# A change to a kernel

A Trainium2 kernel in raw Bass. Each change is traced through the code before it is run; then its result is given, and at the end why.

## The inputs

From the reference program:

~~~python
kernel_name = 'mk_hybrid_d1_jaxref_r4_5c62de'
~~~

The reference program's inputs, by name, type and shape:

~~~text
L0_attn_a_x: float32 [4, 512, 512]
L0_attn_a_gamma: float32 [512]
L0_attn_a_beta: float32 [512]
L0_attn_a_W1: float32 [128, 512]
L0_attn_a_b1: float32 [128]
L0_attn_a_W2: float32 [64, 128]
L0_attn_a_b2: float32 [64]
L0_attn_a_W3: float32 [1, 64]
L0_attn_a_b3: float32 [1]
L0_attn_a_Wqkv: float32 [192, 512]
L0_attn_a_bqkv: float32 [192]
L0_attn_a_Wout: float32 [512, 64]
L0_attn_a_bout: float32 [512]
L0_attn_b_W_attn: float32 [512, 1536]
L0_attn_b_W_proj: float32 [512, 512]
L0_attn_b_lambda_q1: float32 [512]
L0_attn_b_lambda_k1: float32 [512]
L0_attn_b_lambda_q2: float32 [512]
L0_attn_b_lambda_k2: float32 [512]
L0_ffn_w_gate_up: float32 [4096, 512]
L0_ffn_w_down: float32 [512, 2048]
~~~

## The kernel

This version passes the check below. Parts that the changes do not touch are left out, as marked.

~~~python
from collections import Counter
from contextlib import ExitStack
import concourse.bass as bass
from concourse import mybir
ALU = mybir.AluOpType
ACT = mybir.ActivationFunctionType
AX = mybir.AxisListType
F32 = mybir.dt.float32
F32R = mybir.dt.float32r
BF16 = mybir.dt.bfloat16
F16 = mybir.dt.float16
P = 128
B, S, D = 4, 512, 512
NT = S // P
ND = D // P
# ... lines 16 to 18 left out
HB, HDB = 16, 16
INTER = 2048
NI = INTER // P
# ... lines 22 to 33 left out
    def wait_ge(self, sem, value):
        if value > self.seen.get(sem.name, 0):
            self.engine.wait_ge(sem, value)
            self.seen[sem.name] = value
class Chain:
    def __init__(self, queue, sem):
        self.queue, self.sem, self.count = queue, sem, 0
# ... lines 41 to 57 left out
        k.pool, k.sp = Queue(nc.gpsimd), Queue(nc.sync)
        queues = (k.pe, k.dve, k.act, k.pool, k.sp)
        def signal(name):
            return ctx.enter_context(nc.semaphore(name))
        def sb(mem, name, shape, dt=F32):
            return mem.enter_context(nc.sbuf_tensor(name, shape, dt))
        k.flag, k.sb = signal, sb
# ... lines 65 to 86 left out
        for queue in queues:
# ... lines 88 to 102 left out
        for queue in queues:
            queue.wait_ge(a.x_added, B * NT)
        x_added = feed_forward(k, "ffn1", None)
        load_root(k)
        for queue in queues:
            queue.wait_ge(x_added, NT * UNITS_F)
        x_added = attention_b(k)
        load_root(k)
        for queue in queues:
# ... lines 112 to 133 left out
CHUNK = 16
# ... lines 135 to 148 left out
    order = [step for part in FIRST for step in (("project", 0, part), ("split_w2",))[:1 + (part == "turn1")]]
    order.append(("act_row", 0, 1))
    rounds, behind = [], []
# ... lines 152 to 175 left out
    order = [("own_keys", n) for n in range(KEYS_AHEAD)] + [("values", 0)] + [("turn", 0, t) for t in range(NT)]
    side, weighted, places = [], [], []
# ... lines 178 to 185 left out
    def place():
        while places and ("scores", places[0][1], CHUNK - 1, 1) not in order[-3:]:
            order.append(places.pop(0))
# ... lines 189 to 222 left out
    steps = []
# ... lines 224 to 233 left out
    sb, signal = k.sb, k.flag
# ... lines 235 to 245 left out
    a.x_added = signal("x_added_a")
# ... lines 247 to 249 left out
    sb, signal = k.sb, k.flag
# ... lines 251 to 294 left out
    p.ln_var_made, p.ln_sd_made, p.x_shift_made, p.y_made, p.z_made, p.x_plus_y = (
        signal(n) for n in ("ln_var_made", "ln_sd_made", "x_shift_made", "y_made", "z_made", "x_plus_y"))
    p.z_turned, p.xn_made, p.h_done, p.words_made, p.row_bias_made = (
        signal(n) for n in ("z_turned", "xn_made", "h_done", "words_made", "row_bias_made"))
    p.largest_made, p.largest_turned, p.largest_spread, p.scale_made, p.parts_made = (
        signal(n) for n in ("largest_made", "largest_turned", "largest_spread", "scale_made", "parts_made"))
# ... lines 301 to 303 left out
        signal(n) for n in ("qk_done", "qk_hi_made", "qk_split", "v_done", "v_made"))
    p.act_row_made, p.w2_split = signal("act_row_made"), signal("w2_split")
    p.pair_in_made, p.pair_out, p.mid_made, p.mid_read = (
        signal(n) for n in ("pair_in_made", "pair_out", "mid_made", "mid_read"))
# ... lines 308 to 313 left out
def pairs(k, p, a):
    nc, d, ps, x = k.nc, k.d, k.ps, k.x
    pe, dve, act, pool, sp, chain = k.pe, k.dve, k.act, k.pool, k.sp, k.dve_chain
# ... lines 317 to 352 left out
        queue = nc.scalar if t % 2 else nc.sync
# ... lines 354 to 581 left out
    def scalar(kind, *at):
# ... lines 583 to 637 left out
        elif kind == "pair":
            tile, r = at
            act.wait_ge(p.small, p.small_all)
            for g in range(2):
                n = 32 * tile + 2 * r + g
                bank = 2 * (n % 2)
# ... lines 644 to 692 left out
def attention_a(k, p, a, mem, nth):
    nc, ps, x = k.nc, k.ps, k.x
    pe, dve, act, pool, sp, chain = k.pe, k.dve, k.act, k.pool, k.sp, k.dve_chain
    sb, signal = k.sb, k.flag
    N_EX, N_KEYS = 16, 28
    EXP_BANKS, OUT_BANK, SIDE_BANK = (4, 5), 6, 7
# ... lines 699 to 713 left out
        signal(n) for n in ("edges_made", "own_keys_made", "v_aug_made", "mask_turned", "mask_t_made"))
    scores_done, maxes_made, maxes_turned, max_t_made = (
        signal(n) for n in ("scores_done", "maxes_made", "maxes_turned", "max_t_made"))
    exp_in, ex_made, weighted_done, ao_t_made = (
        signal(n) for n in ("exp_in", "ex_made", "weighted_done", "ao_t_made"))
    sums_turned, ao_made, ao_turned, feat_made, out_done = (
        signal(n) for n in ("sums_turned", "ao_made", "ao_turned", "feat_made", "out_done"))
# ... lines 721 to 723 left out
    for step in nth:
        if step[0] not in ("turn", "place", "divide", "feature", "project_a"):
            continue
        bank = SIDE_BANK
        if step[0] in ("divide", "feature", "project_a") and step[1] == B - 1:
            bank, users = (SIDE_BANK, *EXP_BANKS)[users % 3], users + 1
        side_bank[step], side_before[step] = bank, last.get(bank)
        last[bank] = step
    def side_free(step):
        before = side_before[step]
# ... lines 734 to 783 left out
    def tensor(kind, *at):
        step = (kind, *at)
        if kind == "turn":
            b, t = at
            side_free(step)
            bank = ps[:, SIDE_BANK, 0:S // 2].bitcast(BF16)
# ... lines 790 to 881 left out
    def vector(kind, *at):
# ... lines 883 to 889 left out
        elif kind == "divide":
            b, t = at
            sums = ps[:, side_bank[step], 0:2 * P].rearrange("p (u c r) -> p u c r", u=2, r=32)
# ... lines 893 to 902 left out
        elif kind == "project_a":
            b, t = at
            dve.wait_ge(out_done, nth[step])
            nc.vector.tensor_tensor(x[:, NT * b + t, :], x[:, NT * b + t, :], ps[:, side_bank[step], :],
                                    ALU.add).then_inc(a.x_added, 1)
            dve.wait_ge(a.x_added, nth[step])
            x_statistics(k, NT * b + t)
    def scalar(kind, *at):
        step = (kind, *at)
        if kind == "turn":
# ... lines 913 to 915 left out
            nc.scalar.activation(mask_t[:, b % 2, t, :], ps[:, SIDE_BANK, 0:S // 2].bitcast(BF16),
                                 ACT.Copy).then_inc(mask_t_made, 1)
# ... lines 918 to 938 left out
        elif kind == "weighted" and at[1:] == (1, GROUPS - 1, 1):
# ... lines 940 to 943 left out
            nc.scalar.activation(ao_t[:, c % 3, :], ps[:, OUT_BANK, :], ACT.Copy).then_inc(ao_t_made, 1)
        elif kind == "feature":
            b, t = at
            act.wait_ge(ao_turned, nth[step])
            nc.scalar.activation(ao_feat[0:KA, t % 2, :], ps[0:KA, side_bank[step], 0:P],
                                 ACT.Copy).then_inc(feat_made, 1)
    def gpsimd(kind, *at):
# ... lines 951 to 959 left out
        elif kind == "own_keys":
# ... lines 961 to 966 left out
            if n >= N_KEYS:
                before, h_before = divmod(n - N_KEYS, CHUNK)
                pool.wait_ge(exp_in, nth_exp(before, 1, h_before, 1) + 1)
            nc.gpsimd.tensor_scalar(own_keys(n), a.ks[:, c // 2, c % 2, :], a.own_step[:, h:h + 1], None,
                                    ALU.mult).then_inc(own_keys_made, 1)
            own_keys_so_far[0] = n + 1
    own_keys_so_far = [0]
    def v_aug_so_far(n):
        before = list(nth)[:list(nth).index(("own_keys", n))]
        return 4 * sum(step[0] == "values" for step in before)
    def sync(kind, *at):
        if kind == "place":
            c, = at
            sp.wait_ge(max_t_made, c + 1)
            sp.wait_ge(scores_done, 2 * CHUNK * (c + 1))
# ... lines 982 to 986 left out
        values = values.rearrange("p w t h e -> p (w t) h e")
    return values.rearrange("p t (u g c) e -> p (t u) g c e", u=2, c=4)[:, :, g]
OC = 2
CHUNKS = NI // OC
PAIRS = B // 2
# ... lines 992 to 999 stand in the diff
    def wait_ge(self, sem, value):
# ... lines 1001 to 1038 stand in the diff
    pe, dve, act, pool, sp = (Since(queue, k.ffn_before) for queue in (k.pe, k.dve, k.act, k.pool, k.sp))
    WU = ND * 2 * OC * P
    out_dram = d["out"].rearrange("b (t p) n -> b p t n", p=P)
    def signal(part):
# ... lines 1043 to 1049 stand in the diff
    difference_made, operand_hi, lo_by_dve, lo_by_pool = (
# ... lines 1051 to 1058 stand in the diff
        signal(n) for n in ("inner_high_made", "inner_low_made", "in_hi_made", "in_made", "down_done"))
    with ExitStack() as mem:
        raw_up = k.sb(mem, name + "_raw_up", [P, 2, ND, 2, P])
        raw_down = k.sb(mem, name + "_raw_down", [P, 2, D])
        sums = k.sb(mem, name + "_sums", [P, 4, 2, P])
        a_hi = k.sb(mem, name + "_a_hi", [P, 2, 7, 2, P], F32R)
        a_lo = k.sb(mem, name + "_a_lo", [P, 2, 7, 2, P], F32R)
        d_hi = k.sb(mem, name + "_d_hi", [P, 2, OC, D], F32R)
        d_lo = k.sb(mem, name + "_d_lo", [P, 2, OC, D], F32R)
        z = k.sb(mem, name + "_z", [P, NT, D])
# ... lines 1069 to 1100 stand in the diff
                queue.wait_ge(lo_by_dve, len(of_dve) * p + of_dve.index(n) + 1)
        def wait_for_turned(queue, b, halves):
# ... lines 1103 to 1116 stand in the diff
                b, f = at
                pe.wait_ge(z_made, b + 1)
                if b:
                    pe.wait_ge(by_dve if f % 2 else by_act, 2 * b + f // 2 if b > 1 else f // 2 + 1)
                for t in range(NT):
                    i = nc.tensor.transpose(ps[:, turn_bank(b, f), t * P:t * P + P], z[:, t, f * P:f * P + P],
                                            k.ident[:, :])
# ... lines 1124 to 1169 stand in the diff
                    pe.wait_ge(by_dve if t % 2 else by_act, 2 * B)
                n = 0
                for i_part, w_part in ((in_hi, d_hi), (in_lo, d_hi), (in_hi, d_lo)):
                    for o in range(OC):
                        i = nc.tensor.matmul(ps[:, bank, :], i_part[:, b, o, t * P:t * P + P], w_part[:, w, o, :],
                                             start=n == 0, stop=n == 3 * OC - 1)
                        n += 1
                i.then_inc(down_done, 1)
        def vector(kind, *at):
            if kind == "norm":
                b, = at
                dve.wait_ge(z_turned, ND * b)
                if b == 2:
                    operands_made(dve, 0)
                for t in range(NT):
                    n = NT * b + t
                    i = nc.vector.tensor_scalar(z[:, t, :], x[:, n, :], k.x_mv[:, n, 0:1], k.x_rs[:, n:n + 1],
                                                ALU.subtract, ALU.mult)
                i.then_inc(z_made, 1)
            elif kind == "turned" and at[1] % 2:
                b, f = at
                dve.wait_ge(z_turned, ND * b + f + 1)
                if b > 1:
                    operands_made(dve, 0)
                nc.vector.tensor_copy(z_t[:, b % 2, f, :], ps[:, turn_bank(b, f), :]).then_inc(by_dve, 1)
            elif kind == "difference":
                p, n = at
                if n == 1:
                    dve.wait_ge(z_turned, 2 * ND * (p + 1))
                    wait_for_turned(dve, 2 * p + 1, 1)
                    i = nc.vector.tensor_tensor(t_1, b_12, b_11, ALU.subtract)
                elif n == 2:
                    wait_for_turned(dve, 2 * p + 1, 2)
# ... lines 1203 to 1208 stand in the diff
                    wait_for_low(dve, p, 5)
                    dve.wait_ge(difference_made, 4 * p + 2)
                    i = nc.vector.tensor_tensor(t_4, b_21, t_2, ALU.subtract)
                i.then_inc(difference_made, 1)
# ... lines 1213 to 1261 stand in the diff
                nc.vector.tensor_tensor(x[:, n, :], x[:, n, :], ps[:, 6 + t % 2, :], ALU.add).then_inc(x_added, 1)
                if c % CHUNKS == CHUNKS - 1 and not stored:
                    dve.wait_ge(x_added, v + 1)
                    x_statistics(k, n)
        def scalar(kind, *at):
            if kind == "split":
# ... lines 1268 to 1281 stand in the diff
            elif kind == "turned" and at[1] % 2 == 0:
                b, f = at
                act.wait_ge(z_turned, ND * b + f + 1)
                if b > 1:
                    operands_made(act, 0)
                nc.scalar.activation(z_t[:, b % 2, f, :], ps[:, turn_bank(b, f), :], ACT.Copy).then_inc(by_act, 1)
            elif kind == "operand":
                p, n = at
# ... lines 1290 to 1318 stand in the diff
                act.wait_ge(inner_high_made if b else inner_low_made, s + 1)
                act.wait_ge(down_done, 2 * NT * (s // 2))
                nc.scalar.activation(in_hi[:, b, s % 2, :], inner[:, :], ACT.Copy).then_inc(in_hi_made, 1)
        def gpsimd(kind, *at):
            if kind == "sums":
# ... lines 1324 to 1342 stand in the diff
                pool.wait_ge(down_hi_made, s + 1)
                nc.gpsimd.tensor_tensor(d_lo[:, s // 2 % 2, s % 2, :], raw_down[:, s % 2, :],
                                        d_hi[:, s // 2 % 2, s % 2, :].bitcast(F32),
                                        ALU.subtract).then_inc(down_lo_made, 1)
# ... lines 1347 to 1386 stand in the diff
HU = 4
UNITS_B = HB // HU
UNITS = B * UNITS_B
TILES, LAG = HU * NT, 6
def order_of_attention_b():
    order, side, light, divisions, due, half_done = [], [], [], [], [], []
# ... lines 1393 to 1395 left out
    def divide(n, piece):
        order.append(("divide_b", n, piece))
        if n % UNITS_B == UNITS_B - 1 and piece % 2:
            side.append(("project_b", n // UNITS_B, piece // 2))
    def advance():
        if half_done:
            step = half_done.pop()
            order.append((*step, 1))
            if step[0] == "project_b":
                light.append(("stats_b", step[1], step[2]))
            return
        step = side.pop(0)
        if step[0] in ("values_b", "product_b", "project_b"):
            order.append((*step, 0))
            half_done.append(step)
            return
        order.append(step)
# ... lines 1413 to 1439 left out
    side, due = due[:NT // 2], due[NT // 2:]
# ... lines 1441 to 1443 left out
    rows, own, sums = iter(()), iter(()), iter(())
    query_key = []
    for m in range(TILES * (UNITS + 1) + LAG + HU + 4):
# ... lines 1447 to 1463 left out
        if i == (LAG + HU) % TILES and 1 <= n <= UNITS:
            sums = iter([("weighted_b", n - 1, t) for t in range(NT)])
# ... lines 1466 to 1490 left out
def attention_b(k):
    nc, d, ps, x = k.nc, k.d, k.ps, k.x
    pe, dve, act, pool, sp, chain = k.pe, k.dve, k.act, k.pool, k.sp, k.dve_chain
    signal = k.flag
    ROWS, N_EX, SCALE = 97, 10, HDB ** -0.5
    O1_BANKS, O2_BANKS, SUM_BANK, SIDE = (0, 1, 2), (3, 4), 5, (6, 7)
    LAST_BANKS = O1_BANKS + O2_BANKS[:1]
    order = order_of_attention_b()
    nth = numbered(order)
    small, qk_weights, v_weights, proj_weights = (
        signal(n) for n in ("small_b", "weights_b_qk", "weights_b_v", "weights_b_proj"))
    ones_made, zb_made, zb_turned, zt_made, vb_done, vb_made = (
        signal(n) for n in ("ones_made", "zb_made", "zb_turned", "zt_made", "vb_done", "vb_made"))
    qk_done, hi_made, lo_made, max_in, max_made, maxes_turned, max_t_made = (
        signal(n) for n in ("qkb_done", "hi_made", "lo_made", "max_in", "max_made", "maxes_turned_b", "max_t_made_b"))
    exp_in, ex_made, ex_added, ex_added_last, weighted_done, out_sums, sums_done, sums_made = (
        signal(n) for n in ("exp_in_b", "ex_made_b", "ex_added", "ex_added_last", "weighted_done_b", "out_sums",
                            "sums_done", "sums_made"))
    divided, proj_done, x_added, lam_made, lam_exp, lam_spread, q_scale_made = (
        signal(n) for n in ("divided", "proj_done", "x_added_b", "lam_made", "lam_exp", "lam_spread", "q_scale_made"))
# ... lines 1511 to 1515 left out
    for step in order:
        if step[0] in ("turn_b", "place_b", "sums_b") or (
                step[0] in ("values_b", "product_b", "project_b") and step[3] == 0):
            bank = SIDE[len(side_bank) % 2]
# ... lines 1520 to 1523 left out
    def side_free(key):
        before = side_before[key]
# ... lines 1526 to 1539 left out
    with ExitStack() as mem:
        sb = k.sb
# ... lines 1542 to 1589 left out
        def add_exponentials(queue, engine, done, n, t, g, heads, before):
# ... lines 1591 to 1598 left out
            first = ex[:, tile_at(n, 0, g) % N_EX, :] if t == 1 else ex_sum[:, g, :]
            engine.tensor_tensor(ex_sum[:, g, :], first, ex[:, i % N_EX, :], ALU.add).then_inc(done, 1)
        def tensor(kind, *at):
# ... lines 1602 to 1610 left out
            elif kind == "values_b":
                b, t, half = at
                bank = side_bank[step[:3]]
# ... lines 1614 to 1622 left out
            elif kind == "product_b":
                n, i, half = at
                b, c, bank = n // UNITS_B, n % UNITS_B, side_bank[step[:3]]
# ... lines 1626 to 1662 left out
            elif kind == "weighted_b":
# ... lines 1664 to 1668 left out
                for g in range(HU):
                    i, first = tile_at(n, t, g), P * c + 32 * g
# ... lines 1671 to 1686 left out
            elif kind == "project_b":
                b, t, half = at
                bank = side_bank[step[:3]]
# ... lines 1690 to 1870 left out
    one = np.eye(16, dtype=np.float32)
    a["own_head"] = np.concatenate([np.repeat(one, 2, axis=0)] * (HALVES // 2) + [one])
    oc, chunks = 2, NI // 2
    up = of("ffn_w_gate_up").reshape(2, chunks, oc, P, ND, P).transpose(1, 5, 4, 0, 2, 3).reshape(chunks, P, -1)
    down = of("ffn_w_down").T.reshape(chunks, oc, P, D).transpose(0, 2, 1, 3).reshape(chunks, P, -1)
# ... lines 1876 to 1884 left out
    second = (np.arange(P) // HDB % 2).astype(np.float32)
# ... lines 1886 to 1898 left out
~~~

## The check

Each version is built for the chip and then run in the instruction-level simulator with its race detector on. The run must end, and the outputs must be finite and agree with the reference within bounds. A version can fail by a data race, a semaphore race, a deadlock, NaN or inf, wrong values, a read of memory that it has not written, or a refusal by the build. The simulator fills memory that was never written with NaN and refuses most reads of bytes that still belong to an earlier tile.

## Change 1, to the kernel above

~~~diff
--- before.py
+++ after.py
@@ -992,8 +992,14 @@
 UNITS_F = PAIRS * NI
 A_PLACE = {1: 0, 2: 1, 4: 2, 5: 3, 6: 4, 7: 5, 3: 6}
 PRODUCTS = (1, 6, 5, 2, 7, 3, 4)
-FIRST_PRODUCTS = (1, 2, 5, 3, 6, 7, 4)
-LOW_BY_POOL = (3, 4)
+OPERANDS = (1, 2, 3, 8, 6, 5, 7, 4)
+LOW_BY_POOL = (3, 7)
+def plain(s):
+    return s % NI == 0
+def plain_to(s):
+    return s // NI + 1
+def products_of(s):
+    return (11, 21, 12, 22) if plain(s) else PRODUCTS
 class Since:
     def __init__(self, queue, before):
         self.queue, self.before = queue, before
@@ -1001,38 +1007,44 @@
         if value > 0:
             self.queue.wait_ge(sem, value + self.before.get(sem.name, 0))
 def order_of_feed_forward():
-    order = [("load", 0), ("load", 1), ("split", 0, 0), ("norm", 0)] + [("turned", 0, f) for f in range(ND)]
-    order += [("norm", 1), ("operand", 0, 1), ("operand", 0, 2)] + [("turned", 1, f) for f in range(ND)]
-    order += [("product", 0, 1), ("first_copy", 0), ("sums", 0), ("difference", 0, 1), ("operand", 0, 5),
-              ("split", 0, 1), ("split", 0, 2), ("product", 0, 2), ("gate_low", 0), ("operand", 0, 3),
-              ("difference", 0, 2), ("operand", 0, 6), ("product", 0, 5), ("fifth_copy", 0), ("difference", 0, 3),
-              ("operand", 0, 7), ("product", 0, 3), ("difference", 0, 4), ("operand", 0, 4), ("product", 0, 6),
-              ("second_sum", 0), ("sums", 1), ("split", 1, 0), ("split", 1, 1), ("product", 0, 7), ("third_sum", 0),
-              ("up_high", 0), ("gate_high", 0), ("split", 1, 2), ("split_down", 0), ("load", 2), ("inner_high", 0),
-              ("low_high", 0), ("product", 0, 4), ("up_low", 0), ("inner_low", 0), ("low_low", 0), ("norm", 2)]
+    def split(s):
+        return [("split", s, part) for part in ((0, 1) if plain(s) else (2, 0, 1))] if s < UNITS_F else []
+    def load_up(s):
+        return [("load_up", s)] if s < UNITS_F else []
+    def behind(s):
+        steps = [("split_down", s)] + [("load_down", s + 2)] * (s + 2 < UNITS_F)
+        return steps + [("sums", s + 2)] * (s + 2 < UNITS_F and not plain(s + 2))
+    order = [("load_up", 0), ("load_down", 0), ("load_up", 1), ("load_down", 1)] + split(0) + load_up(2)
+    order += [("norm", 0)] + [("turned", 0, f) for f in range(ND)] + [("norm", 1), ("sums", 1)]
+    order += [("operand", 0, 1), ("operand", 0, 2)] + [("turned", 1, f) for f in range(ND)]
+    order += [("product", 0, 11), ("product", 0, 21), ("operand", 0, 3), ("operand", 0, 8), ("product", 0, 12),
+              ("product", 0, 22), ("difference", 0, 1), ("difference", 0, 2), ("operand", 0, 6), ("operand", 0, 5)]
+    order += split(1) + load_up(3) + [("gate_low", 0), ("difference", 0, 3), ("operand", 0, 7), ("difference", 0, 4),
+                                      ("operand", 0, 4), ("gate_high", 0), ("inner_low", 0), ("inner_high", 0),
+                                      ("low_low", 0), ("low_high", 0)] + behind(0) + [("norm", 2)]
     for s in range(1, UNITS_F):
         side = [[], []]
         if s == 1:
             side = [[("turned", 2, f) for f in range(ND)] + [("norm", 3)], [("turned", 3, f) for f in range(ND)]]
         elif s % 2 == 0:
-            side = [[("down", s // 2 - 1, b, t) for t in range(NT)] for b in (1, 0)]
+            side = [[("down", s // 2 - 1, b, t) for t in range(NT)] for b in (0, 1)]
+        if plain(s):
+            order += [("product", s, 11), ("operand", 1, 6), ("operand", 1, 5), ("gate_low", s)] + split(s + 1)
+            order += load_up(s + 3) + [("product", s, 21)] + side[0]
+            order += [("product", s, 12), ("gate_high", s), ("difference", 1, 3), ("operand", 1, 7),
+                      ("difference", 1, 4)] + behind(s)
+            order += side[1] + [("inner_low", s), ("low_low", s), ("product", s, 22), ("operand", 1, 4),
+                                ("inner_high", s), ("low_high", s)]
+            continue
         if s == NI - 2:
-            order += [("difference", 1, i) for i in range(1, 4)]
-        after = {}
-        if s == NI - 1:
-            after = {n: [("operand", 1, n)] for n in PRODUCTS}
-            after[5].append(("difference", 1, 4))
-        next_split = s + 1 < UNITS_F
-        order += [("product", s, 1), ("first_copy", s)] + after.get(1, []) + [("sums", s + 1)] * next_split
-        order += [("product", s, 6), ("second_sum", s)] + after.get(6, [])
-        order += [("product", s, 5), ("fifth_copy", s)] + after.get(5, [])
-        order += [("split", s + 1, part) for part in range(2)] * next_split
-        order += [("product", s, 2), ("gate_low", s)] + after.get(2, []) + side[0]
-        order += [("product", s, 7), ("third_sum", s)] + after.get(7, [])
-        order += [("product", s, 3), ("gate_high", s), ("up_high", s)] + after.get(3, [])
-        order += [("split", s + 1, 2)] * next_split + [("split_down", s)] + [("load", s + 2)] * (s + 2 < UNITS_F)
-        order += side[1] + [("inner_high", s), ("low_high", s), ("product", s, 4), ("up_low", s), ("inner_low", s),
-                            ("low_low", s)] + after.get(4, [])
+            order += [("difference", 1, 1), ("difference", 1, 2)]
+        after = {n: [("operand", 1, 8 if n == 4 else n)] if s == NI - 1 else [] for n in (1, 2, 3, 4)}
+        order += [("product", s, 1), ("first_copy", s)] + after[1] + split(s + 1)[:1]
+        order += [("product", s, 6), ("second_sum", s)] + split(s + 1)[1:] + load_up(s + 3)
+        order += [("product", s, 5), ("fifth_sum", s), ("product", s, 2), ("gate_low", s)] + after[2] + side[0]
+        order += [("product", s, 7), ("up_high", s), ("product", s, 3), ("gate_sum", s), ("gate_high", s)] + after[3]
+        order += behind(s) + side[1] + [("inner_high", s), ("low_high", s), ("product", s, 4), ("up_low", s),
+                                        ("inner_low", s), ("low_low", s)] + after[4]
     return order + [("down", UNITS_F // 2 - 1, b, t) for b in (1, 0) for t in range(NT)]
 def feed_forward(k, name, stored):
     nc, d, ps, x = k.nc, k.d, k.ps, k.x
@@ -1043,7 +1055,8 @@
         if part not in k.ffn_flags:
             k.ffn_flags[part] = k.flag(f"ffn_{part}")
         return k.ffn_flags[part]
-    loaded = [signal("loaded_even"), signal("loaded_odd")]
+    up_loaded = [signal("up_loaded_even"), signal("up_loaded_odd")]
+    down_loaded = [signal("down_loaded_even"), signal("down_loaded_odd")]
     var_made, sd_made, x_added = (k.flag(f"{name}_{n}") for n in ("var_made", "sd_made", "x_added"))
     z_made, z_turned, by_act, by_dve = (
         signal(n) for n in ("z_made", "z_turned", "turned_by_act", "turned_by_dve"))
@@ -1051,8 +1064,8 @@
         signal(n) for n in ("difference_made", "operand_hi", "lo_by_dve", "lo_by_pool"))
     sums_made, w_hi_made, w_lo_made, down_hi_made, down_lo_made = (
         signal(n) for n in ("sums_made", "w_hi_made", "w_lo_made", "down_hi_made", "down_lo_made"))
-    product_done, first_made, fifth_made, second_made, third_made = (
-        signal(n) for n in ("product_done", "first_made", "fifth_made", "second_made", "third_made"))
+    product_done, first_made, fifth_made, second_made = (
+        signal(n) for n in ("product_done", "first_made", "fifth_made", "second_made"))
     gate_low_made, gate_sum_made, gate_high_made, up_high_made, up_low_made = (
         signal(n) for n in ("gate_low_made", "gate_sum_made", "gate_high_made", "up_high_made", "up_low_made"))
     inner_high_made, inner_low_made, in_hi_made, in_made, down_done = (
@@ -1069,32 +1082,43 @@
         z_t = k.sb(mem, name + "_z_t", [P, 2, ND, S])
         b_hi = k.sb(mem, name + "_b_hi", [P, 7, 2, S], F32R)
         b_lo = k.sb(mem, name + "_b_lo", [P, 7, 2, S], F32R)
-        first, second, third, fifth, gate_0, gate_1, up_0, up_1 = (
-            k.sb(mem, name + "_" + part, [P, S])
-            for part in ("first", "second", "third", "fifth", "gate_0", "gate_1", "up_0", "up_1"))
+        first = k.sb(mem, name + "_first", [P, 2, S])
+        second, fifth, gate_0, gate_1, up_0, up_1 = (
+            k.sb(mem, name + "_" + part, [P, S]) for part in ("second", "fifth", "gate_0", "gate_1", "up_0", "up_1"))
         in_hi = k.sb(mem, name + "_in_hi", [P, 2, OC, S], F32R)
         in_lo = k.sb(mem, name + "_in_lo", [P, 2, OC, S], F32R)
         t_1, t_2, t_3, t_4 = z[:, 0:2, :], z[:, 2:4, :], z_t[:, 1, 0:2, :], z[:, 0:2, :]
         b_11, b_21, b_12, b_22 = z_t[:, 0, 0:2, :], z_t[:, 0, 2:4, :], z_t[:, 1, 0:2, :], z_t[:, 1, 2:4, :]
-        operand_of = {1: b_11, 2: b_21, 3: b_22, 4: t_4, 5: t_1, 6: t_2, 7: t_3}
+        operand_of = {1: b_11, 2: b_21, 3: b_22, 4: t_4, 5: t_1, 6: t_2, 7: t_3, 8: b_12}
         differences_before = {4: 4, 5: 1, 6: 2, 7: 3}
-        operand_order = (FIRST_PRODUCTS, PRODUCTS)
-        low_order = [[[n for n in one if (n in LOW_BY_POOL) == by_pool] for by_pool in (False, True)]
-                     for one in operand_order]
+        by_queue = [[n for n in OPERANDS if (n in LOW_BY_POOL) == by_pool] for by_pool in (False, True)]
+        def products_before(s):
+            return 7 * s - 3 * plain_to(s - 1) if s > 0 else 0
         def products_to(s, n):
-            return 7 * s + (PRODUCTS if s else FIRST_PRODUCTS).index(n) + 1
+            return products_before(s) + products_of(s).index(n) + 1
+        def sevens_to(s):
+            return s + 1 - plain_to(s)
+        def parts_to(s, part):
+            before = 3 * s - plain_to(s - 1) if s else 0
+            return before + (part + 1 if plain(s) else (2, 0, 1).index(part) + 1)
+        def last_part(s):
+            return parts_to(s, 1)
+        def place(n):
+            return 3 if n == 8 else n - 1
         def bank_x(s):
             return ps[:, 3 * (s % 2), :]
         def bank_y(s):
             return ps[:, 3 * (s % 2) + 1, :]
         def bank_z(s):
             return ps[:, 3 * (s % 2) + 2, :]
+        def nth_down(c, b, t):
+            return 2 * NT * c + NT * (b if c < UNITS_F // 2 - 1 else 1 - b) + t
         def turn_bank(b, f):
             return 6 + f % 2 if b > 1 else (6, 7, 4, 5)[f]
         def hi_of(p, n):
-            return 7 * p + operand_order[p].index(n) + 1
+            return 8 * p + OPERANDS.index(n) + 1
         def wait_for_low(queue, p, n):
-            of_dve, of_pool = low_order[p]
+            of_dve, of_pool = by_queue
             if n in LOW_BY_POOL:
                 queue.wait_ge(lo_by_pool, len(of_pool) * p + of_pool.index(n) + 1)
             else:
@@ -1103,14 +1127,15 @@
             queue.wait_ge(by_act, 2 * b + halves)
             queue.wait_ge(by_dve, 2 * b + halves)
         def operands_made(queue, p):
-            queue.wait_ge(operand_hi, 7 * p + 7)
-            queue.wait_ge(lo_by_dve, 5 * p + 5)
+            queue.wait_ge(operand_hi, 8 * p + 8)
+            queue.wait_ge(lo_by_dve, 6 * p + 6)
             queue.wait_ge(lo_by_pool, 2 * p + 2)
         def parts_of(s, part):
             i = s % 2
-            at = (slice(0, 2), slice(2, 3), slice(3, 7))[part]
+            tiles = 2 if plain(s) else 1
+            at = (slice(0, 2), slice(2, 2 + tiles), slice(3, 7))[part]
             to = [halves[:, i, at].rearrange("p i h n -> p (i h) n") for halves in (a_hi, a_lo)]
-            source = (raw_up[:, i, :, 0, :], raw_up[:, i, 2:4, 1, :], sums.rearrange("p i h n -> p (i h) n"))[part]
+            source = (raw_up[:, i, :, 0, :], raw_up[:, i, ND - 2 * tiles:ND, 1, :], sums.rearrange("p i h n -> p (i h) n"))[part]
             return source, *to
         def tensor(kind, *at):
             if kind == "turned":
@@ -1124,46 +1149,53 @@
                 i.then_inc(z_turned, 1)
             elif kind == "product":
                 s, n = at
-                p = s // NI
-                bank = bank_x(s) if n in (1, 2) else bank_y(s) if n in (6, 7, 4) else bank_z(s)
-                if n == 1:
+                if n in (1, 11):
                     pe.wait_ge(gate_low_made, s - 1)
-                elif n == 6:
-                    pe.wait_ge(up_low_made, s - 1)
+                elif n in (6, 21):
+                    pe.wait_ge(inner_low_made, s - 1)
+                    if plain(s - 1):
+                        pe.wait_ge(inner_high_made, s)
+                elif n in (5, 12):
+                    pe.wait_ge(gate_high_made, s - 1)
+                    pe.wait_ge(by_dve, 4 if s else 0)
+                elif n == 22:
+                    pe.wait_ge(inner_low_made, s)
                     pe.wait_ge(by_act, 4)
-                elif n == 5:
-                    pe.wait_ge(gate_sum_made, s - 1)
-                    if s:
-                        pe.wait_ge(by_dve, 4)
                 elif n == 2:
-                    pe.wait_ge(first_made, s + 1)
+                    pe.wait_ge(first_made, sevens_to(s))
                 elif n == 7:
-                    pe.wait_ge(second_made, s + 1)
+                    pe.wait_ge(second_made, sevens_to(s))
                 elif n == 3:
-                    pe.wait_ge(fifth_made, s + 1)
+                    pe.wait_ge(fifth_made, sevens_to(s))
                 elif n == 4:
-                    pe.wait_ge(third_made, s + 1)
-                part = 0 if n in (1, 2) else 1 if n == 4 else 2
-                opens = n in (1, 6, 5)
-                place = n - 1
-                for m, (b_part, a_part) in enumerate(((b_hi, a_hi), (b_lo, a_hi), (b_hi, a_lo))):
-                    if m == 0:
-                        pe.wait_ge(w_hi_made, 3 * s + part + 1)
-                        pe.wait_ge(operand_hi, hi_of(p, n))
-                    elif m == 1:
-                        wait_for_low(pe, p, n)
-                    else:
-                        pe.wait_ge(w_lo_made, 3 * s + part + 1)
-                    for h in range(2):
-                        i = nc.tensor.matmul(bank, a_part[:, s % 2, A_PLACE[n], h, :], b_part[:, place, h, :],
-                                             start=opens and (m, h) == (0, 0), stop=(m, h) == (2, 1),
-                                             skip_group_check=not opens)
+                    pe.wait_ge(up_high_made, sevens_to(s))
+                bank = {1: bank_x, 2: bank_x, 11: bank_x, 6: bank_y, 7: bank_y, 4: bank_y, 21: bank_y, 5: bank_z,
+                        3: bank_z, 12: bank_z}[n](s) if n != 22 else bank_y(s + 1)
+                factors = {11: ((0, 0, 1), (0, 1, 2)), 21: ((1, 2, 1), (1, 3, 2)), 12: ((0, 0, 8), (0, 1, 3)),
+                           22: ((1, 2, 8), (1, 3, 3))}.get(n)
+                if factors is None:
+                    factors = ((0 if n in (1, 2) else 1 if n == 4 else 2, A_PLACE[n], n),)
+                opens = n not in (2, 7, 3, 4)
+                for which, (part, a_at, operand) in enumerate(factors):
+                    for m, (b_part, a_part) in enumerate(((b_hi, a_hi), (b_lo, a_hi), (b_hi, a_lo))):
+                        if m == 0:
+                            pe.wait_ge(w_hi_made, parts_to(s, part))
+                            pe.wait_ge(operand_hi, hi_of(s // NI, operand))
+                        elif m == 1:
+                            wait_for_low(pe, s // NI, operand)
+                        else:
+                            pe.wait_ge(w_lo_made, parts_to(s, part))
+                        for h in range(2):
+                            i = nc.tensor.matmul(bank, a_part[:, s % 2, a_at, h, :], b_part[:, place(operand), h, :],
+                                                 start=opens and (which, m, h) == (0, 0, 0),
+                                                 stop=(which, m, h) == (len(factors) - 1, 2, 1),
+                                                 skip_group_check=not opens)
                 i.then_inc(product_done, 1)
             elif kind == "down":
                 c, b, t = at
-                w, v = c % 2, 2 * NT * c + NT * (1 - b) + t
+                w, v = c % 2, nth_down(c, b, t)
                 bank = 6 + t % 2
-                pe.wait_ge(in_made, 4 * c + 2 + (1 if b else 2))
+                pe.wait_ge(in_made, 4 * c + 4)
                 pe.wait_ge(down_lo_made, OC * c + OC)
                 pe.wait_ge(x_added, v - 1)
                 if c == 0:
@@ -1203,6 +1235,8 @@
                     dve.wait_ge(difference_made, 4 * p + 1)
                     i = nc.vector.tensor_tensor(t_2, b_22, t_1, ALU.subtract)
                 elif n == 3:
+                    dve.wait_ge(operand_hi, hi_of(p, 8))
+                    wait_for_low(dve, p, 8)
                     i = nc.vector.tensor_tensor(t_3, b_22, b_12, ALU.subtract)
                 else:
                     dve.wait_ge(operand_hi, hi_of(p, 5))
@@ -1213,49 +1247,68 @@
             elif kind == "operand" and at[1] not in LOW_BY_POOL:
                 p, n = at
                 dve.wait_ge(operand_hi, hi_of(p, n))
-                nc.vector.tensor_tensor(b_lo[:, n - 1], operand_of[n], b_hi[:, n - 1].bitcast(F32),
+                nc.vector.tensor_tensor(b_lo[:, place(n)], operand_of[n], b_hi[:, place(n)].bitcast(F32),
                                         ALU.subtract).then_inc(lo_by_dve, 1)
             elif kind == "second_sum":
                 s, = at
                 dve.wait_ge(product_done, products_to(s, 6))
-                dve.wait_ge(first_made, s + 1)
-                nc.vector.tensor_tensor(second[:, :], first[:, :], bank_y(s), ALU.add).then_inc(second_made, 1)
-            elif kind == "third_sum":
+                dve.wait_ge(first_made, sevens_to(s))
+                dve.wait_ge(gate_sum_made, sevens_to(s) - 1)
+                nc.vector.tensor_tensor(second[:, :], first[:, s % 2, :], bank_y(s), ALU.add).then_inc(second_made, 1)
+            elif kind == "fifth_sum":
+                s, = at
+                dve.wait_ge(product_done, products_to(s, 5))
+                dve.wait_ge(up_high_made, sevens_to(s) - 1)
+                nc.vector.tensor_tensor(fifth[:, :], first[:, s % 2, :], bank_z(s), ALU.add).then_inc(fifth_made, 1)
+            elif kind == "up_high":
                 s, = at
                 dve.wait_ge(product_done, products_to(s, 7))
-                dve.wait_ge(up_high_made, s)
-                nc.vector.tensor_tensor(third[:, :], first[:, :], bank_y(s), ALU.add).then_inc(third_made, 1)
-            elif kind == "gate_high":
+                dve.wait_ge(fifth_made, sevens_to(s))
+                dve.wait_ge(inner_high_made, s)
+                nc.vector.tensor_tensor(up_1[:, :], fifth[:, :], bank_y(s), ALU.add).then_inc(up_high_made, 1)
+            elif kind == "gate_sum":
                 s, = at
                 dve.wait_ge(product_done, products_to(s, 3))
-                dve.wait_ge(second_made, s + 1)
+                dve.wait_ge(second_made, sevens_to(s))
                 dve.wait_ge(in_hi_made, 2 * s)
+                dve.wait_ge(in_made, 2 * s)
                 nc.vector.tensor_tensor(gate_1[:, :], second[:, :], bank_z(s), ALU.add).then_inc(gate_sum_made, 1)
             elif kind == "inner_high":
                 s, = at
                 dve.wait_ge(gate_high_made, s + 1)
-                dve.wait_ge(up_high_made, s + 1)
-                nc.vector.tensor_tensor(gate_1[:, :], gate_1[:, :], up_1[:, :], ALU.mult).then_inc(inner_high_made, 1)
+                if plain(s):
+                    dve.wait_ge(product_done, products_to(s, 22))
+                else:
+                    dve.wait_ge(up_high_made, sevens_to(s))
+                up = bank_y(s + 1) if plain(s) else up_1[:, :]
+                nc.vector.tensor_tensor(gate_1[:, :], gate_1[:, :], up, ALU.mult).then_inc(inner_high_made, 1)
             elif kind == "up_low":
                 s, = at
                 dve.wait_ge(product_done, products_to(s, 4))
                 dve.wait_ge(in_hi_made, 2 * s)
-                nc.vector.tensor_tensor(up_0[:, :], first[:, :], bank_y(s), ALU.add).then_inc(up_low_made, 1)
+                dve.wait_ge(in_made, 2 * s)
+                nc.vector.tensor_tensor(up_0[:, :], first[:, s % 2, :], bank_y(s), ALU.add).then_inc(up_low_made, 1)
             elif kind == "inner_low":
                 s, = at
                 dve.wait_ge(gate_low_made, s + 1)
-                dve.wait_ge(up_low_made, s + 1)
-                nc.vector.tensor_tensor(up_0[:, :], gate_0[:, :], up_0[:, :], ALU.mult).then_inc(inner_low_made, 1)
+                if plain(s):
+                    dve.wait_ge(product_done, products_to(s, 21))
+                    dve.wait_ge(in_hi_made, 2 * s)
+                    dve.wait_ge(in_made, 2 * s)
+                else:
+                    dve.wait_ge(up_low_made, sevens_to(s))
+                up = bank_y(s) if plain(s) else up_0[:, :]
+                nc.vector.tensor_tensor(up_0[:, :], gate_0[:, :], up, ALU.mult).then_inc(inner_low_made, 1)
             elif kind in ("low_high", "low_low"):
                 s, = at
                 b, inner = (1, gate_1) if kind == "low_high" else (0, up_0)
-                dve.wait_ge(in_hi_made, 2 * s + (1 if b else 2))
+                dve.wait_ge(in_hi_made, 2 * s + (1 if bool(b) != plain(s) else 2))
                 nc.vector.tensor_tensor(in_lo[:, b, s % 2, :], inner[:, :],
                                         in_hi[:, b, s % 2, :].bitcast(F32),
                                         ALU.subtract).then_inc(in_made, 1)
             elif kind == "down":
                 c, b, t = at
-                v = 2 * NT * c + NT * (1 - b) + t
+                v = nth_down(c, b, t)
                 n = NT * (2 * (c // CHUNKS) + b) + t
                 dve.wait_ge(down_done, v + 1)
                 dve.wait_ge(x_added, v + 1 - 2 * NT)
@@ -1268,14 +1321,14 @@
                 s, part = at
                 source, hi, _ = parts_of(s, part)
                 if part == 2:
-                    act.wait_ge(sums_made, 4 * s + 4)
+                    act.wait_ge(sums_made, 4 * sevens_to(s))
                 else:
-                    act.wait_ge(loaded[s % 2], 32 * (s // 2 + 1))
-                act.wait_ge(product_done, 7 * (s - 1))
+                    act.wait_ge(up_loaded[s % 2], 16 * (s // 2 + 1))
+                act.wait_ge(product_done, products_before(s - 1))
                 nc.scalar.activation(hi, source, ACT.Copy).then_inc(w_hi_made, 1)
             elif kind == "split_down":
                 s, = at
-                act.wait_ge(loaded[s % 2], 32 * (s // 2 + 1))
+                act.wait_ge(down_loaded[s % 2], 16 * (s // 2 + 1))
                 act.wait_ge(down_done, 2 * NT * (s // 2 - 1))
                 nc.scalar.activation(d_hi[:, s // 2 % 2, s % 2, :], raw_down[:, s % 2, :],
                                      ACT.Copy).then_inc(down_hi_made, 1)
@@ -1290,29 +1343,31 @@
                 if n in differences_before:
                     act.wait_ge(difference_made, 4 * p + differences_before[n])
                 else:
-                    wait_for_turned(act, 2 * p + (n == 3), 1 if n == 1 else 2)
-                if p:
-                    act.wait_ge(product_done, products_to(NI * p - 1, n))
-                nc.scalar.activation(b_hi[:, n - 1], operand_of[n], ACT.Copy).then_inc(operand_hi, 1)
+                    wait_for_turned(act, 2 * p + (n in (3, 8)), 1 if n in (1, 8) else 2)
+                if n == 4:
+                    act.wait_ge(product_done, products_to(NI * p, 22))
+                elif p:
+                    act.wait_ge(product_done, products_to(NI * p - 1, 4 if n == 8 else n))
+                nc.scalar.activation(b_hi[:, place(n)], operand_of[n], ACT.Copy).then_inc(operand_hi, 1)
             elif kind == "first_copy":
                 s, = at
                 act.wait_ge(product_done, products_to(s, 1))
-                act.wait_ge(up_low_made, s)
-                nc.scalar.activation(first[:, :], bank_x(s), ACT.Copy).then_inc(first_made, 1)
-            elif kind == "fifth_copy":
-                s, = at
-                act.wait_ge(product_done, products_to(s, 5))
-                act.wait_ge(up_high_made, s)
-                nc.scalar.activation(fifth[:, :], bank_z(s), ACT.Copy).then_inc(fifth_made, 1)
+                act.wait_ge(inner_low_made, s - 1)
+                nc.scalar.activation(first[:, s % 2, :], bank_x(s), ACT.Copy).then_inc(first_made, 1)
             elif kind == "gate_low":
                 s, = at
-                act.wait_ge(product_done, products_to(s, 2))
+                act.wait_ge(product_done, products_to(s, 11 if plain(s) else 2))
                 act.wait_ge(inner_low_made, s)
                 nc.scalar.activation(gate_0[:, :], bank_x(s), ACT.Silu).then_inc(gate_low_made, 1)
             elif kind == "gate_high":
                 s, = at
-                act.wait_ge(gate_sum_made, s + 1)
-                nc.scalar.activation(gate_1[:, :], gate_1[:, :], ACT.Silu).then_inc(gate_high_made, 1)
+                if plain(s):
+                    act.wait_ge(product_done, products_to(s, 12))
+                    act.wait_ge(in_made, 2 * s)
+                else:
+                    act.wait_ge(gate_sum_made, sevens_to(s))
+                nc.scalar.activation(gate_1[:, :], bank_z(s) if plain(s) else gate_1[:, :],
+                                     ACT.Silu).then_inc(gate_high_made, 1)
             elif kind in ("inner_high", "inner_low"):
                 s, = at
                 b, inner = (1, gate_1) if kind == "inner_high" else (0, up_0)
@@ -1324,19 +1379,22 @@
                 s, = at
                 i = s % 2
                 gate, up = raw_up[:, i, :, 0, :], raw_up[:, i, :, 1, :]
-                pool.wait_ge(loaded[i], 32 * (s // 2 + 1))
-                pool.wait_ge(w_hi_made, 3 * s)
+                pool.wait_ge(up_loaded[i], 16 * (s // 2 + 1))
+                if s > 1:
+                    pool.wait_ge(w_hi_made, parts_to(s - 1, 0))
+                    pool.wait_ge(w_lo_made, parts_to(s - 1, 0))
+                made = 4 * (sevens_to(s) - 1)
                 nc.gpsimd.tensor_tensor(sums[:, 0], up[:, 0:2], up[:, 2:4], ALU.add).then_inc(sums_made, 1)
                 nc.gpsimd.tensor_tensor(sums[:, 2], gate[:, 0:2], up[:, 0:2], ALU.subtract).then_inc(sums_made, 1)
-                pool.wait_ge(sums_made, 4 * s + 2)
+                pool.wait_ge(sums_made, made + 2)
                 nc.gpsimd.tensor_tensor(sums[:, 1], sums[:, 0], gate[:, 0:2], ALU.subtract).then_inc(sums_made, 1)
-                pool.wait_ge(sums_made, 4 * s + 3)
+                pool.wait_ge(sums_made, made + 3)
                 nc.gpsimd.tensor_tensor(sums[:, 3], gate[:, 2:4], sums[:, 1], ALU.subtract).then_inc(sums_made, 1)
-                pool.wait_ge(sums_made, 4 * s + 4)
+                pool.wait_ge(sums_made, made + 4)
             elif kind == "split":
                 s, part = at
                 source, hi, lo = parts_of(s, part)
-                pool.wait_ge(w_hi_made, 3 * s + part + 1)
+                pool.wait_ge(w_hi_made, parts_to(s, part))
                 nc.gpsimd.tensor_tensor(lo, source, hi.bitcast(F32), ALU.subtract).then_inc(w_lo_made, 1)
             elif kind == "split_down":
                 s, = at
@@ -1347,40 +1405,39 @@
             elif kind == "operand" and at[1] in LOW_BY_POOL:
                 p, n = at
                 pool.wait_ge(operand_hi, hi_of(p, n))
-                nc.gpsimd.tensor_tensor(b_lo[:, n - 1], operand_of[n], b_hi[:, n - 1].bitcast(F32),
+                nc.gpsimd.tensor_tensor(b_lo[:, place(n)], operand_of[n], b_hi[:, place(n)].bitcast(F32),
                                         ALU.subtract).then_inc(lo_by_pool, 1)
-            elif kind == "up_high":
-                s, = at
-                pool.wait_ge(third_made, s + 1)
-                pool.wait_ge(fifth_made, s + 1)
-                pool.wait_ge(inner_high_made, s)
-                nc.gpsimd.tensor_tensor(up_1[:, :], third[:, :], fifth[:, :], ALU.add).then_inc(up_high_made, 1)
         def sync(kind, *at):
-            if kind == "load":
+            if kind == "load_up":
                 s, = at
                 c, o = s % NI // OC, s % OC
-                sp.wait_ge(w_lo_made, 3 * (s - 1))
+                if s > 1:
+                    sp.wait_ge(w_lo_made, last_part(s - 2))
+                up = d["w_ffn"][c][:, 0:WU].rearrange("p (f g o n) -> p f g o n", f=ND, g=2, o=OC)
+                nc.sync.dma_start(raw_up[:, s % 2], up[:, :, :, o, :]).then_inc(up_loaded[s % 2], 16)
+            elif kind == "load_down":
+                s, = at
+                c, o = s % NI // OC, s % OC
                 sp.wait_ge(down_lo_made, s - 1)
-                up = d["w_ffn"][c][:, 0:WU].rearrange("p (f g o n) -> p f g o n", f=ND, g=2, o=OC)
-                nc.sync.dma_start(raw_up[:, s % 2], up[:, :, :, o, :]).then_inc(loaded[s % 2], 16)
                 nc.sync.dma_start(raw_down[:, s % 2, :], d["w_ffn"][c][:, WU + o * D:WU + o * D + D]).then_inc(
-                    loaded[s % 2], 16)
+                    down_loaded[s % 2], 16)
             elif kind == "down" and stored and at[0] % CHUNKS == CHUNKS - 1 and at[2] == NT - 1:
                 c, b, t = at
                 batch = 2 * (c // CHUNKS) + b
-                sp.wait_ge(x_added, 2 * NT * c + NT * (1 - b) + t + 1)
+                sp.wait_ge(x_added, nth_down(c, b, t) + 1)
                 nc.sync.dma_start(out_dram[batch], x[:, NT * batch:NT * batch + NT, :]).then_inc(stored, 16)
         x_rsqrt(k, var_made, sd_made)
         for step in order_of_feed_forward():
             for program in (tensor, vector, scalar, gpsimd, sync):
                 program(*step)
+    sevens = UNITS_F - PAIRS
     for flags, count in (
-            (loaded, 16 * UNITS_F), ((z_made,), B), ((z_turned,), ND * B), ((by_act, by_dve), 2 * B),
-            ((difference_made,), 4 * PAIRS), ((operand_hi,), 7 * PAIRS), ((lo_by_dve,), 5 * PAIRS),
-            ((lo_by_pool,), 2 * PAIRS), ((sums_made,), 4 * UNITS_F), ((w_hi_made, w_lo_made), 3 * UNITS_F),
-            ((down_hi_made, down_lo_made), UNITS_F), ((product_done,), 7 * UNITS_F),
-            ((first_made, fifth_made, second_made, third_made, gate_low_made, gate_sum_made, gate_high_made,
-              up_high_made, up_low_made, inner_high_made, inner_low_made), UNITS_F),
+            (up_loaded + down_loaded, 8 * UNITS_F), ((z_made,), B), ((z_turned,), ND * B), ((by_act, by_dve), 2 * B),
+            ((difference_made,), 4 * PAIRS), ((operand_hi,), 8 * PAIRS), ((lo_by_dve,), 6 * PAIRS),
+            ((lo_by_pool,), 2 * PAIRS), ((sums_made,), 4 * sevens), ((w_hi_made, w_lo_made), 3 * UNITS_F - PAIRS),
+            ((down_hi_made, down_lo_made), UNITS_F), ((product_done,), 7 * sevens + 4 * PAIRS),
+            ((first_made, fifth_made, second_made, gate_sum_made, up_high_made, up_low_made), sevens),
+            ((gate_low_made, gate_high_made, inner_high_made, inner_low_made), UNITS_F),
             ((in_hi_made, in_made), 2 * UNITS_F), ((down_done,), NT * UNITS_F)):
         k.ffn_before.update({flag.name: count for flag in flags})
     return x_added
~~~

### Trace

1. Hunks in order.
 - Constants: `OPERANDS`, `LOW_BY_POOL = (3, 7)`, `plain`, `plain_to`, `products_of`.
 - Order: units 0 and 16 run four plain products 11, 21, 12, 22; loads split into up and down; `down` halves reordered.
 - Semaphores: `loaded` becomes `up_loaded`/`down_loaded`; `third_made` goes.
 - Buffers: `first` gets two slots, `third` goes; counting helpers; operand 8 shares place 3 with operand 4.
 - PE: new bank waits, product 22 in `bank_y(s + 1)`, two-factor products.
 - DVE: `fifth_sum`, `up_high` moved here, plain `inner_*` reading PSUM, `nth_down`.
 - ACT: split waits, operand 8, `gate_high` from PSUM, no `fifth_copy`.
 - Pool: sums guard, `up_high` gone. SP: two load kinds. Final counts.

2. Counts. NI=16, UNITS_F=32. `products_before`: s=1 gives 7-3=4; s=16 gives 112-3=109; s=17 gives 119-6=113. `sevens_to`: 0, 1, 15, 16 for s=0, 1, 16, 17. `parts_to(0,1)`=2; unit 1 takes 3, 4, 5 for parts 2, 0, 1; unit 16 takes 48, 49. Totals: 94 parts, 210+8=218 products, 120 sums, 16·16=256 for each load semaphore. `ffn_before` gives 3·32-2, 7·30+8, 4·30, 8·32. All agree.

3. Arithmetic of a plain unit. Part 1 with `tiles = 2` fills slots 2:4 from `raw_up[:, i, 0:4, 1, :]`; part 0 fills 0:2 with the gate. Product 11 multiplies gate halves by operands 1, 2 (batch 0), 12 by 8, 3 (batch 1); 21 and 22 do so for up. `start` is set only at `(0,0,0)`, `stop` at `(1,2,1)`: one group per bank. Seven-product units: fifth = P1+P5, `up_high` adds P6+P7, `gate_sum` is P1+P6+P5+P3, `up_low` is P1+P6+P7+P4. The old sums regrouped, so values agree.

4. Does accumulation overtake a reader of a partial bank? Product 7 waits `second_made`, 3 waits `fifth_made`, 4 waits `up_high_made`, 2 waits `first_made`; each is incremented by the reader of that bank. No overlap.

5. Bank reuse. Product 22 of unit 0 writes bank 4, which `turn_bank(b, 2)` used; `pe.wait_ge(by_act, 4)` covers both copies. Unit 1's product 6 takes bank 4, which `inner_high(0)` reads: `pe.wait_ge(inner_high_made, s)` under `plain(s - 1)`. Unit 1's product 5 takes bank 5, last turned by DVE: `by_dve` 4. Unit 2: banks 0, 1, 2 wait for `gate_low`, `inner_low`, `gate_high` of unit 0 (counts 1). Unit 16's product 22 takes bank 4 from unit 15: `inner_low_made` 16, after `up_low(15)`. Unit 17's product 6 then waits `inner_high_made` 17. Closed.

6. Place 3 is shared by operands 8 and 4. Operand 4 on ACT waits `products_to(NI * p, 22)`, the last user of 8; its low half on DVE waits `operand_hi`, so it inherits this. Operand 8 of pair 1 waits product 4 of unit 15. Emission is 1, 2, 3, 8, 6, 5, 7, 4 in pair 0; in pair 1 units 15 and 16 give 1, 2, 3, 8 then 6, 5, 7, 4. DVE lows come as 1, 2, 8, 6, 5, 4, Pool lows as 3, 7, as `by_queue` counts. Operands 6, 5, 7 in unit 16 wait for their unit-15 products, which is right since plain products do not use them.

7. Is b_12 overwritten by t_3 too early? Difference 3 waits `hi_of(p, 8)` and `wait_for_low(dve, p, 8)`; difference 1's read is finished by difference 2's wait on `difference_made`. Difference 4 over t_1 waits operand 5 high and low. `norm(2)` and `turned(2, f)` use `operands_made` with 8, 6, 2, and all those operands precede. Closed.

8. Weight buffers. `load_up(2)` waits `w_lo_made` 2, both parts of unit 0; `load_up(3)` waits 5. ACT's reads are ordered because Pool's split waits `w_hi_made`. `sums(2)` waits 4 on both semaphores: unit 1's part 2 is first in its order, so it is included. `sums(17)` waits 48, beyond 45, unit 15's part 2; `made` is 60 after fifteen sums units. ACT's split waits `products_before(s - 1)`, everything through s-2, so the a_hi slot is free. Each load on one semaphore follows the wait on its previous one, so the Trainium skill's warning about two DMAs in flight on one semaphore is met.

9. Element buffers. `first_copy(s)` overwrites slot s%2, from s-2: `inner_low_made` s-1 follows `up_low`; `gate_sum` and `up_high` waited for second and fifth, so DVE had observed those reads done. Plain `gate_high` waits `in_made` 2s, covering DVE's read of gate_1 and, through `in_hi_made`, ACT's. Plain `inner_low` waits both counts before writing up_0. In `low_*`, `bool(b) != plain(s)` gives 1 to the first half, low in plain units and high elsewhere, matching ACT's order. The new multiplies have one PSUM input each. Eight [P, S] buffers remain, so space is unchanged.

10. Down order. For c<15, v is 8c+4b+t; for c=15, b=1 comes first, matching the final list. At c=15, b=1, t=0, DVE waits x_added 120+1-8=113, but the same x tile was last added at v=116, needing 117. A race? DVE also waits `down_done` 121, whose matmul waited `x_added` v-1=119. Thus 117 is implied. Banks 6 and 7 still alternate, and `in_made` 4c+4 covers both halves.

11. Deadlock, unit 0. ACT: splits, turned, operands 1, 2, 3, 8, 6, 5, split(1), gate_low, 7, 4. Operand 4 waits product 22, which needs operands 8, 3 and by_act 4. Split(1) waits sums(1), earlier on Pool. DVE's operand-4 low precedes `inner_low(0)`, with no return edge. Unit 16: PE runs 11, 21, four downs, 12, four downs, 22; downs need `in_made` 32 from unit 15, and 22 needs `inner_low(15)`. ACT's copies wait `down_done` 64, emitted before them. SP: load_up(s+3) needs split(s+1), load_down(s+2) needs split_down(s), both ahead on Pool. No cycle.

12. Remaining: whether left-out lines still name `loaded` or `FIRST_PRODUCTS` cannot be seen; printed uses are all replaced. The riskiest new access is product 22 in the other parity's bank_y, closed by the `plain(s - 1)` wait on `inner_high_made`. The thin wait in step 10 is covered through PE. No fault found; the forecast is a pass.

Verdict before the run: it passes the check (chance of passing: 87 in 100).

### Result

The version passed the check. It also gave the right result on a Trainium2 chip.

## Why change 1 passed

A near version deadlocked:

~~~text
DeadlockException: Deadlock detected!
simulate(): machine quiescent with 47 timeline(s) still parked — deadlock:
  core 0 I-23172: parked on SemWait { wait: SyncWait { sync_type: semaphore, id: 184, ant_name: Some("ffn_operand_hi"), wait_mode: sem_ge_imm, wait_value: Some(16), wait_reg: None }, receive_overhead_ns: 7 }
  core 0 I-23175: parked on SemWait { wait: SyncWait { sync_type: semaphore, id: 192, ant_name: Some("ffn_product_done"), wait_mode: sem_ge_imm, wait_value: Some(113), wait_reg: None }, receive_overhead_ns: 8 }
[cut]
~~~

From that version to this one:

~~~diff
--- before.py
+++ after.py
@@ -1033,6 +1033,7 @@
             order += load_up(s + 3) + [("product", s, 21)] + side[0]
             order += [("product", s, 12), ("gate_high", s), ("difference", 1, 3), ("operand", 1, 7),
-                      ("difference", 1, 4), ("operand", 1, 4)] + behind(s)
-            order += side[1] + [("inner_low", s), ("low_low", s), ("product", s, 22), ("inner_high", s), ("low_high", s)]
+                      ("difference", 1, 4)] + behind(s)
+            order += side[1] + [("inner_low", s), ("low_low", s), ("product", s, 22), ("operand", 1, 4),
+                                ("inner_high", s), ("low_high", s)]
             continue
         if s == NI - 2:
~~~

The riskiest place is unit 16, where operands 4 and 8 share a slot through `place(n)`. ACT's copy of operand 4 therefore waits for `products_to(NI * p, 22)`, which is 109 + 4 = 113. Each queue runs its own steps in the emitted order, so the position of ("operand", 1, 4) decides.

Here it follows `side[1]`, `inner_low`, `low_low` and product 22, so everything product 22 needs comes earlier on every queue.

The near version emitted operand 4 before `behind(s)` and `side[1]`. ACT parks on `ffn_product_done` 113. DVE's low half of operand 4 waits `hi_of(1, 4)` = 16, the parked `ffn_operand_hi` wait. The DVE adds of `side[1]` stand behind it. `side[1]` is `down` 7, b=1, v = 60 to 63, and PE's third matmul group waits `x_added` 61, which the add of v=60 would give. So PE never reaches product 22.

The message shows the two waits; the PE link is read from the code, because the list is cut. The rule, from the code: a step waiting for a product must not precede, on its queue or on a queue waiting for it, work that the product's queue needs first. The chip run agreed with the pass.

The trace in hindsight. Step 11 decided it, but only in part. For unit 0 it followed operand 4 on both ACT and DVE. For unit 16 it listed PE's order and the waits on `in_made` 32 and `down_done` 64, without placing operand 4 or the `x_added` waits of the eight downs, and concluded "No cycle". The conclusion is true; the edge that the near version broke was left out. Step 6 named the wait on product 22 and its reason.

Step 12 left open whether unprinted lines still use removed names; the pass settles that for the build. The count checks in steps 2, 8 and 10 hold on recount.

To carry over. When a shared slot makes one queue wait for a late product, list every step emitted between that wait and the product, on each queue, and check that the product's queue needs none of those held behind the wait.
